# Relational GAT layer: ordering of the tensor engine's accesses to the shared `rel_CH` PSUM bank in the pipelined period body

A Trainium2 kernel in raw Bass, reviewed for correctness before it was run.

## The reference

~~~python
import numpy as np
import jax
import jax.numpy as jnp
def _softmax(x, axis=-1):
    return jax.nn.softmax(x, axis=axis)
def _gelu(x):
    return jax.nn.gelu(x, approximate=True)
def _silu(x):
    return jax.nn.silu(x)
def _sigmoid(x):
    return jax.nn.sigmoid(x)
def _layernorm(x, axis=-1, eps=1e-05):
    m = jnp.mean(x, axis=axis, keepdims=True)
    v = jnp.var(x, axis=axis, keepdims=True)
    return (x - m) / jnp.sqrt(v + eps)
def _scatter_add(tgt, idx, src, axis=0):
    return tgt.at[idx].add(src)
def _segment_sum(src, seg, n):
    return jax.ops.segment_sum(src, seg, n)
kernel_name = 'mk_gnn_ffn_d2_gnn_r16_51acbf'
def setup_inputs(seed: int=0):
    np.random.seed(seed)
    _w = jnp.asarray
    def _rec_inputs():
        import jax
        import jax.numpy as jnp
        _gk = jax.random.key(seed)
        x = -0.0002117 + 1 * jax.random.normal(jax.random.fold_in(_gk, 1), (6250, 256), jnp.float32)
        src = jax.random.randint(jax.random.fold_in(_gk, 2), (100000,), 0, 6250, jnp.int32)
        dst = jax.random.randint(jax.random.fold_in(_gk, 3), (100000,), 0, 6250, jnp.int32)
        _o = jnp.argsort(dst, stable=True)
        src = src[_o]
        dst = dst[_o]
        edge_attr_8 = -0.00019784 + 0.999804 * jax.random.normal(jax.random.fold_in(_gk, 12), (100000, 8), jnp.float32)
        edge_type_8 = jax.random.randint(jax.random.fold_in(_gk, 14), (100000,), 0, 8, jnp.int32)
        return (x, src, dst, edge_attr_8, edge_type_8)
    x, src, dst, edge_attr_8, edge_type_8 = _rec_inputs()
    def _L0_gnn_setup():
        import jax, jax.numpy as jnp
        import numpy as np
        N = 6250
        E = 50000
        FEAT = 256
        HEADS = 8
        HEAD_DIM = FEAT // HEADS
        SCALING = HEAD_DIM ** (-0.5)
        key = jax.random.key(seed)
        ks = jax.random.split(key, 8)
        w_scale = (2.0 / (FEAT + FEAT)) ** 0.5
        return {'nfeat': jax.random.normal(ks[0], (N, FEAT), dtype=jnp.float32), 'attn_bias': jax.random.normal(ks[1], (E, HEADS), dtype=jnp.float32), 'Wq': jax.random.normal(ks[2], (FEAT, FEAT), dtype=jnp.float32) * w_scale, 'Wk': jax.random.normal(ks[3], (FEAT, FEAT), dtype=jnp.float32) * w_scale, 'Wv': jax.random.normal(ks[4], (FEAT, FEAT), dtype=jnp.float32) * w_scale, 'Wo': jax.random.normal(ks[5], (FEAT, FEAT), dtype=jnp.float32) * w_scale, 'src': jax.random.randint(ks[6], (E,), 0, N, dtype=jnp.int32), 'dst': jax.random.randint(ks[7], (E,), 0, N, dtype=jnp.int32)}
    _L0_gnn_all = _L0_gnn_setup()
    _L0_gnn_in = {k: v for k, v in _L0_gnn_all.items() if k in ('Wq', 'Wk', 'Wv', 'Wo')}
    del _L0_gnn_all
    def _L0_ffn_setup():
        import jax, jax.numpy as jnp
        import numpy as np
        C = 256
        HID = 1024
        E = 8
        TEMP = 1.0
        key = jax.random.key(seed)
        ks = jax.random.split(key, 7)
        x = jax.random.normal(ks[0], (8, 1024, C), dtype=jnp.float32)
        W1 = jax.random.normal(ks[1], (C, HID), dtype=jnp.float32) * 0.02
        b1 = jnp.zeros((HID,), dtype=jnp.float32)
        Wg = jax.random.normal(ks[2], (HID, E), dtype=jnp.float32) * 0.02
        bg = jnp.zeros((E,), dtype=jnp.float32)
        Wd = jax.random.normal(ks[3], (E, HID, C), dtype=jnp.float32) * 0.02
        bd = jnp.zeros((E, C), dtype=jnp.float32)
        return {'x': x, 'W1': W1, 'b1': b1, 'Wg': Wg, 'bg': bg, 'Wd': Wd, 'bd': bd}
    _L0_ffn_all = _L0_ffn_setup()
    _L0_ffn_in = {k: v for k, v in _L0_ffn_all.items() if k in ('W1', 'b1', 'Wg', 'bg', 'Wd', 'bd')}
    del _L0_ffn_all
    def _L1_gnn_setup():
        import jax, jax.numpy as jnp
        import numpy as np
        N, E, R, H, D = (1875, 18750, 8, 8, 32)
        IN_F = 256
        NEG_SLOPE = 0.2
        key = jax.random.key(seed)
        k = jax.random.split(key, 6)
        x = jax.random.normal(k[0], (N, IN_F), dtype=jnp.float32)
        W = jax.random.normal(k[1], (R, H * D, IN_F), dtype=jnp.float32) * 0.05
        attn_src = jax.random.normal(k[2], (H, D), dtype=jnp.float32) * 0.1
        attn_dst = jax.random.normal(k[3], (H, D), dtype=jnp.float32) * 0.1
        edge_index = jax.random.randint(k[4], (2, E), 0, N, dtype=jnp.int64) if jax.config.read('jax_enable_x64') else jax.random.randint(k[4], (2, E), 0, N, dtype=jnp.int32)
        edge_type = jax.random.randint(k[5], (E,), 0, R, dtype=edge_index.dtype)
        return dict(x=x, W=W, attn_src=attn_src, attn_dst=attn_dst, edge_index=edge_index, edge_type=edge_type)
    _L1_gnn_all = _L1_gnn_setup()
    _L1_gnn_in = {k: v for k, v in _L1_gnn_all.items() if k in ('W', 'attn_src', 'attn_dst')}
    del _L1_gnn_all
    def _L1_ffn_setup():
        import jax, jax.numpy as jnp
        import numpy as np
        NUM_EXPERTS = 8
        TOP_K = 2
        B, S, D = (8, 512, 256)
        def _moe(tokens, router_w, w1, b1, w2, b2):
            N = tokens.shape[0]
            E = router_w.shape[0]
            logits = tokens.astype(jnp.float32) @ router_w.astype(jnp.float32).T
            probs = jax.nn.softmax(logits, axis=-1)
            rw, re = jax.lax.top_k(probs, TOP_K)
            if TOP_K > 1:
                rw = rw / jnp.maximum(rw.sum(-1, keepdims=True), 1e-12)
            rw = rw.astype(tokens.dtype)
            combine = jnp.zeros((N, E), tokens.dtype).at[jnp.arange(N)[:, None], re].set(rw)
            out = tokens
            for e in range(E):
                h = jax.nn.gelu(tokens @ w1[e] + b1[e], approximate=False)
                y = h @ w2[e] + b2[e]
                out = out + combine[:, e:e + 1] * y
            return out
        key = jax.random.key(seed)
        ks = jax.random.split(key, 4)
        scale = 1.0 / np.sqrt(D).astype(np.float32)
        return {'input_embeddings': jax.random.normal(ks[0], (B, S, D), jnp.float32), 'router_w': jax.random.normal(ks[1], (NUM_EXPERTS, D), jnp.float32) * scale, 'w1': jax.random.normal(ks[2], (NUM_EXPERTS, D, D), jnp.float32) * scale, 'b1': jnp.zeros((NUM_EXPERTS, D), jnp.float32), 'w2': jax.random.normal(ks[3], (NUM_EXPERTS, D, D), jnp.float32) * scale, 'b2': jnp.zeros((NUM_EXPERTS, D), jnp.float32)}
    _L1_ffn_all = _L1_ffn_setup()
    _L1_ffn_in = {k: v for k, v in _L1_ffn_all.items() if k in ('router_w', 'w1', 'b1', 'w2', 'b2')}
    del _L1_ffn_all
    return {'x': x, 'src': src, 'dst': dst, 'edge_attr_8': edge_attr_8, 'edge_type_8': edge_type_8, 'L0_gnn_Wq': _L0_gnn_in['Wq'], 'L0_gnn_Wk': _L0_gnn_in['Wk'], 'L0_gnn_Wv': _L0_gnn_in['Wv'], 'L0_gnn_Wo': _L0_gnn_in['Wo'], 'L0_ffn_W1': _L0_ffn_in['W1'], 'L0_ffn_b1': _L0_ffn_in['b1'], 'L0_ffn_Wg': _L0_ffn_in['Wg'], 'L0_ffn_bg': _L0_ffn_in['bg'], 'L0_ffn_Wd': _L0_ffn_in['Wd'], 'L0_ffn_bd': _L0_ffn_in['bd'], 'L1_gnn_W': _L1_gnn_in['W'], 'L1_gnn_attn_src': _L1_gnn_in['attn_src'], 'L1_gnn_attn_dst': _L1_gnn_in['attn_dst'], 'L1_ffn_router_w': _L1_ffn_in['router_w'], 'L1_ffn_w1': _L1_ffn_in['w1'], 'L1_ffn_b1': _L1_ffn_in['b1'], 'L1_ffn_w2': _L1_ffn_in['w2'], 'L1_ffn_b2': _L1_ffn_in['b2']}
def reference(x, src, dst, edge_attr_8, edge_type_8, L0_gnn_Wq, L0_gnn_Wk, L0_gnn_Wv, L0_gnn_Wo, L0_ffn_W1, L0_ffn_b1, L0_ffn_Wg, L0_ffn_bg, L0_ffn_Wd, L0_ffn_bd, L1_gnn_W, L1_gnn_attn_src, L1_gnn_attn_dst, L1_ffn_router_w, L1_ffn_w1, L1_ffn_b1, L1_ffn_w2, L1_ffn_b2):
    import jax
    import jax.numpy as jnp
    def _L0_gnn_ref(nfeat, attn_bias, Wq, Wk, Wv, Wo, src, dst):
        import jax, jax.numpy as jnp
        import numpy as np
        N = 6250
        E = 50000
        FEAT = 256
        HEADS = 8
        HEAD_DIM = FEAT // HEADS
        SCALING = HEAD_DIM ** (-0.5)
        n = nfeat.shape[0]
        q = (nfeat @ Wq.T).reshape(n, HEADS, HEAD_DIM) / SCALING
        k = (nfeat @ Wk.T).reshape(n, HEADS, HEAD_DIM)
        v = (nfeat @ Wv.T).reshape(n, HEADS, HEAD_DIM)
        attn = jnp.einsum('ehd,ehd->eh', k[src], q[dst])
        attn = attn + attn_bias
        m = jax.ops.segment_max(attn, dst, num_segments=n)
        a = jnp.exp(attn - m[dst])
        s = jax.ops.segment_sum(a, dst, num_segments=n)
        a = a / s[dst]
        out = jax.ops.segment_sum(v[src] * a[:, :, None], dst, num_segments=n)
        return out.reshape(n, FEAT) @ Wo.T
    def _L0_ffn_ref(x, W1, b1, Wg, bg, Wd, bd):
        import jax, jax.numpy as jnp
        import numpy as np
        C = 256
        HID = 1024
        E = 8
        TEMP = 1.0
        orig_shape = x.shape
        xf = x.reshape(-1, orig_shape[-1])
        H = jax.nn.gelu(xf @ W1 + b1, approximate=False)
        probs = jax.nn.softmax((H @ Wg + bg) / TEMP, axis=-1)
        assign = jnp.argmax(probs, axis=-1)
        out = jnp.zeros_like(xf)
        for e in range(Wd.shape[0]):
            y = H @ Wd[e] + bd[e]
            sel = (assign == e)[:, None]
            out = out + jnp.where(sel, probs[:, e:e + 1] * y, 0.0)
        return out.reshape(orig_shape)
    def _L1_gnn_ref(x, W, attn_src, attn_dst, edge_index, edge_type):
        import jax, jax.numpy as jnp
        import numpy as np
        N, E, R, H, D = (1875, 18750, 8, 8, 32)
        IN_F = 256
        NEG_SLOPE = 0.2
        n = x.shape[0]
        r = W.shape[0]
        h, d = attn_src.shape
        h_all = jnp.einsum('nf,rof->rno', x, W).reshape(r, n, h, d)
        src, dst = (edge_index[0], edge_index[1])
        h_src = h_all[edge_type, src]
        h_dst = h_all[edge_type, dst]
        scores = jnp.einsum('ehd,hd->eh', h_src, attn_src) + jnp.einsum('ehd,hd->eh', h_dst, attn_dst)
        scores = jnp.where(scores > 0, scores, NEG_SLOPE * scores)
        amax = jnp.maximum(jax.ops.segment_max(scores, dst, num_segments=n), 0.0)
        w = jnp.exp(scores - amax[dst])
        denom = jax.ops.segment_sum(w, dst, num_segments=n) + 1e-12
        w = w / denom[dst]
        msg = h_src * w[..., None]
        out = jax.ops.segment_sum(msg, dst, num_segments=n)
        return out.reshape(n, h * d)
    def _L1_ffn_ref(input_embeddings, router_w, w1, b1, w2, b2):
        import jax, jax.numpy as jnp
        import numpy as np
        NUM_EXPERTS = 8
        TOP_K = 2
        B, S, D = (8, 512, 256)
        def _moe(tokens, router_w, w1, b1, w2, b2):
            N = tokens.shape[0]
            E = router_w.shape[0]
            logits = tokens.astype(jnp.float32) @ router_w.astype(jnp.float32).T
            probs = jax.nn.softmax(logits, axis=-1)
            rw, re = jax.lax.top_k(probs, TOP_K)
            if TOP_K > 1:
                rw = rw / jnp.maximum(rw.sum(-1, keepdims=True), 1e-12)
            rw = rw.astype(tokens.dtype)
            combine = jnp.zeros((N, E), tokens.dtype).at[jnp.arange(N)[:, None], re].set(rw)
            out = tokens
            for e in range(E):
                h = jax.nn.gelu(tokens @ w1[e] + b1[e], approximate=False)
                y = h @ w2[e] + b2[e]
                out = out + combine[:, e:e + 1] * y
            return out
        b, s, d = input_embeddings.shape
        tokens = input_embeddings.reshape(b * s, d)
        return _moe(tokens, router_w, w1, b1, w2, b2).reshape(b, s, d)
    edge_index = jnp.stack([src, dst])
    x = x + _L0_gnn_ref(_layernorm(x, axis=-1), edge_attr_8, L0_gnn_Wq, L0_gnn_Wk, L0_gnn_Wv, L0_gnn_Wo, src, dst)
    x = x + _L0_ffn_ref(_layernorm(x, axis=-1)[None], L0_ffn_W1, L0_ffn_b1, L0_ffn_Wg, L0_ffn_bg, L0_ffn_Wd, L0_ffn_bd)[0]
    x = x + _L1_gnn_ref(_layernorm(x, axis=-1), L1_gnn_W, L1_gnn_attn_src, L1_gnn_attn_dst, edge_index, edge_type_8)
    x = x + _L1_ffn_ref(_layernorm(x, axis=-1)[None], L1_ffn_router_w, L1_ffn_w1, L1_ffn_b1, L1_ffn_w2, L1_ffn_b2)[0]
    return x
_drawn_inputs = setup_inputs
def setup_inputs(seed=0):
    import zlib
    import numpy as np
    out = dict(_drawn_inputs(seed))
    spreads = {'L0_ffn_b1': (0.0, 0.457),
     'L0_ffn_bg': (0.0, 0.376),
     'L0_ffn_bd': (0.0, 0.426),
     'L1_ffn_b1': (0.0, 0.376),
     'L1_ffn_b2': (0.0, 0.1)}
    factors = {'L0_ffn_Wg': 2.697, 'L0_ffn_Wd': 2.888}
    for name, (base, spread) in spreads.items():
        noise = np.random.default_rng([zlib.crc32(name.encode()), seed]).standard_normal(out[name].shape)
        drawn = base * np.exp(spread * noise) if base else spread * noise
        out[name] = jnp.asarray(drawn.astype(out[name].dtype))
    for name, factor in factors.items():
        out[name] = (out[name] * factor).astype(out[name].dtype)
    return out
~~~

## The kernel before

This version failed with a data race:

~~~text
PsumBankConflict: PSUM bank conflict (core 0): PE WRITE(rel_CH) and the earlier DVE READ(rel_CH) both use PSUM bank 4, partitions 0-31, and nothing orders them: the earlier instruction is DVE instruction #5277 and engine PE is only synchronized with DVE instructions through #5273. Two engines may not access one 2048-byte PSUM bank within the same 32-partition quadrant at the same time, reads included and whether or not their bytes overlap (here partitions 0-0 on DVE and 0-127 on PE): the bank is one single-ported RAM per partition and the hardware does not arbitrate. On trn2 the NEFF runs to completion and NRT reports TRAINIUM_NC_ERROR_TYPE_PSUM_COLLISION (NRT_EXEC_COMPLETED_WITH_ERR, code 1004), a colliding read can return corrupted data and a colliding Activation or DVE write is mostly dropped; measured for every pairing of a PE write, an Activation read or write and a DVE read or write in one block, clean across quadrants and across banks. Order the two with a semaphore wait, or put them on different banks. (neuron-cc's scheduler fences such pairs, in a pass concourse does not run; Tile serializes the accesses to each PSUM bank.)
[cut]
~~~

Parts that the change does not touch are left out, as marked.

~~~python
from contextlib import ExitStack
import concourse.bass as bass
from concourse import mybir
ALU = mybir.AluOpType
ACT = mybir.ActivationFunctionType
AX = mybir.AxisListType
F32 = mybir.dt.float32
BF16 = mybir.dt.bfloat16
I32 = mybir.dt.int32
U32 = mybir.dt.uint32
P = 128
N, FEAT, HEADS = 6250, 256, 8
DH = FEAT // HEADS
E = 100000
RELS = 8
EXPERTS = 8
HID = 1024
BLOCKS = 50
NPAD = BLOCKS * P
LAST_BLOCK = (N - 1) // P
PAD_NODE = LAST_BLOCK * P + P - 1
TILES = -(-E // P)
TROWS = TILES + 1
IT = 16
CHUNKS = 16
STEPS = -(-(TILES + LAST_BLOCK) // IT) * IT
ITS = STEPS // IT
SPAD = STEPS + IT
CS = SPAD // CHUNKS
SGROUPS = -(-SPAD // P)
CLEN = CS * P
assert CS * CHUNKS == SPAD
BIG = 1e30
SORTED = (NPAD + EXPERTS * (P - 1)) // P
SORTED += SORTED % 2
PACK = 64
assert BLOCKS <= PACK and PACK ** 4 <= 2 ** 24
QSCALE = float(DH) ** 0.5
LN_EPS = 1e-5
NUMC = FEAT + HEADS
class Shared:
    pass
def new_sem(nc, m, name):
    m.phase_sems.append(nc.alloc_semaphore(name=name))
# ... lines 45 to 60 left out
def constants(nc, m):
    with ExitStack() as ctx:
        s = sems(nc, m, "const", "raw pool link")
        tmp = ctx.enter_context(nc.sbuf_tensor("const_i", [P, 128], I32))
        hm = ctx.enter_context(nc.sbuf_tensor("const_h", [P, 16], I32))
        hf = ctx.enter_context(nc.sbuf_tensor("const_hf", [P, 16], F32))
# ... lines 67 to 89 left out
def merge_path(nc, m, d):
    with ExitStack() as ctx:
        s = sems(nc, m, "path", "load pool link rows psb jt jtc jout g0 g1 g2 gt gc sent end")
        sb = lambda n, sh, dt: ctx.enter_context(nc.sbuf_tensor(f"path_{n}", sh, dt))
# ... lines 94 to 112 left out
        pend = ctx.enter_context(nc.psum_tensor("path_pend", [P, 2, 512], F32))
        pjt = ctx.enter_context(nc.psum_tensor("path_pjt", [SGROUPS, P], F32))
# ... lines 115 to 193 left out
        pt = [ctx2.enter_context(nc.psum_tensor(f"turn_p{i}", [P, 512], F32)) for i in range(4)]
        typf = ctx2.enter_context(nc.sbuf_tensor("turn_typ", [P, SGROUPS * P], F32))
        srcf = ctx2.enter_context(nc.sbuf_tensor("turn_src", [P, SGROUPS * P], F32))
        dstf = ctx2.enter_context(nc.sbuf_tensor("turn_dst", [P, SGROUPS * P], F32))
# ... lines 198 to 223 left out
def segment_starts(nc, m, d):
    with ExitStack() as ctx:
        s = sems(nc, m, "starts", "load link")
        ids = ctx.enter_context(nc.sbuf_tensor("starts_ids", [P, CLEN + 2], I32))
        edge = ctx.enter_context(nc.sbuf_tensor("starts_edge", [1, 3, CHUNKS], I32))
        edgef = ctx.enter_context(nc.sbuf_tensor("starts_edgef", [1, 2, CHUNKS], F32))
# ... lines 230 to 259 left out
def edge_bias(nc, m, d, S):
    with ExitStack() as ctx:
        s = sems(nc, m, "bias", "pool load link tsel g0 g1 tp tc")
        rows = ctx.enter_context(nc.sbuf_tensor("bias_rows", [P, 2, P * HEADS], F32))
        pt = [ctx.enter_context(nc.psum_tensor(f"bias_p{i}", [P, 4, P], F32)) for i in range(4)]
# ... lines 265 to 296 left out
def shared(nc, ctx, m):
    sb = lambda n, sh, dt: ctx.enter_context(nc.sbuf_tensor(n, sh, dt))
    m.phase_sems = []
    m.passed = ctx.enter_context(nc.semaphore("passed"))
# ... lines 301 to 319 left out
def scores_attention(nc, m, d, S):
    PAIRS = IT // 2
    with ExitStack() as ctx:
        s = sems(nc, m, "dot", "staged pair_used masks turned turned_sb q_rows summed added")
        k_in = [new_sem(nc, m, f"dot_k_in{i}") for i in range(8)]
        sb = lambda nm, sh, dt: ctx.enter_context(nc.sbuf_tensor(f"dot_{nm}", sh, dt))
        K = sb("K", [P, 8, FEAT], F32)
        stage = sb("stage", [P, IT], I32)
        OH = sb("OH", [P, IT, P], BF16)
        OHT = sb("OHT", [P, IT, P], F32)
        prod = sb("prod", [P, 2, 2 * FEAT], F32)
        ST = sb("ST", [P, IT * HEADS], F32)
        TP = [ctx.enter_context(nc.psum_tensor(f"dot_TP{i}", [P, 1024], BF16)) for i in range(2)]
        QP = [ctx.enter_context(nc.psum_tensor(f"dot_QP{i}", [P, 2 * FEAT], F32)) for i in range(4)]
# ... lines 334 to 424 left out
def segment_softmax(nc, m, S, floor, name):
    with ExitStack() as ctx:
        s = sems(nc, m, name, "turned copied dve pe rows neg exp back back_copied")
        sb = lambda nm, sh, dt: ctx.enter_context(nc.sbuf_tensor(f"{name}_{nm}", sh, dt))
        SC = sb("SC", [P, CLEN], F32)
        M = sb("M", [P, CLEN], F32)
        row = sb("row", [1, 2, P + 1], F32)
        col = sb("col", [P, 2], F32)
        pt = [ctx.enter_context(nc.psum_tensor(f"{name}_p{i}", [P, 512], F32)) for i in range(4)]
        pr = ctx.enter_context(nc.psum_tensor(f"{name}_pr", [1, P], F32))
        pc = ctx.enter_context(nc.psum_tensor(f"{name}_pc", [P, 1], F32))
        Sv = S[:, :].rearrange("p (hc g) -> p g hc", g=CS)
        QUADS = -(-CS // 4)
# ... lines 438 to 511 left out
def aggregate(nc, m, S, table, idx, name):
    LEAD = 4
    PAIRS = IT // 2
    with ExitStack() as ctx:
        s = sems(nc, m, name, "staged masks weighted weights cleared sums added")
        v_in = [new_sem(nc, m, f"{name}_v_in{i}") for i in range(IT)]
        sb = lambda nm, sh, dt: ctx.enter_context(nc.sbuf_tensor(f"{name}_{nm}", sh, dt))
        V = sb("V", [P, IT, FEAT], F32)
        stage = sb("stage", [P, IT], I32)
        OH = sb("OH", [P, IT, P], F32)
        U = sb("U", [P, IT, NUMC], F32)
        AP_ = [ctx.enter_context(nc.psum_tensor(f"{name}_AP{i}", [P, 512], F32)) for i in range(2)]
        SP = [ctx.enter_context(nc.psum_tensor(f"{name}_SP{i}", [P, 512], F32)) for i in range(4)]
# ... lines 525 to 651 left out
def norm_front(nc, m, ctx, name, tiles, banks=2):
    f = Shared()
    f.s = sems(nc, m, name, "stats mv eps rstd normed turned yT")
    sb = lambda nm, sh, dt: ctx.enter_context(nc.sbuf_tensor(f"{name}_{nm}", sh, dt))
# ... lines 656 to 660 left out
    T = [ctx.enter_context(nc.psum_tensor(f"{name}_T{i}", [P, 512], F32)) for i in range(banks)]
# ... lines 662 to 690 left out
def project_attention(nc, m, d):
    with ExitStack() as ctx:
# ... lines 693 to 695 left out
        sb = lambda nm, sh, dt: ctx.enter_context(nc.sbuf_tensor(f"qkv_{nm}", sh, dt))
        f = norm_front(nc, m, ctx, "qkv", BLOCKS)
        W = sb("W", [P, 2, 3 * FEAT], F32)
        X = sb("X", [P, 2, FEAT], F32)
        KV = sb("KV", [P, 2, 2 * FEAT], F32)
        Q = [ctx.enter_context(nc.psum_tensor(f"qkv_Q{i}", [P, 512], F32)) for i in range(2)]
        KVP = [ctx.enter_context(nc.psum_tensor(f"qkv_KV{i}", [P, 512], F32)) for i in range(2)]
        LEAD = 5
# ... lines 704 to 778 left out
def attend_and_route(nc, m, d):
    KC = HID // P
    with ExitStack() as ctx:
# ... lines 782 to 785 left out
        sb = lambda nm, sh, dt: ctx.enter_context(nc.sbuf_tensor(f"gate_{nm}", sh, dt))
# ... lines 787 to 793 left out
        X = sb("X", [P, 2, FEAT], F32)
        O = sb("O", [P, 2, FEAT], F32)
        OT = sb("OT", [P, 2, FEAT], F32)
        HT = sb("HT", [P, 2, HID], F32)
        r = sb("r", [P, 2, HEADS], F32)
        TO = ctx.enter_context(nc.psum_tensor("gate_TO", [P, 512], F32))
        OUT = ctx.enter_context(nc.psum_tensor("gate_OUT", [P, 512], F32))
        LG = ctx.enter_context(nc.psum_tensor("gate_LG", [P, 512], F32))
        HB = [ctx.enter_context(nc.psum_tensor(f"gate_HB{i}", [P, 512], F32)) for i in range(2)]
        LOADS = 7
        LEAD = 6
# ... lines 805 to 920 left out
def hidden_features(pe, s, yT, W1, HB, turned, t):
    KC = HID // P
# ... lines 923 to 931 left out
def sort_by_expert(nc, m, d):
    BE = BLOCKS * EXPERTS
    with ExitStack() as ctx:
        s = sems(nc, m, "sort", "link shifted powed pidx counted chosen")
        sb = lambda nm, sh, dt: ctx.enter_context(nc.sbuf_tensor(f"sort_{nm}", sh, dt))
# ... lines 937 to 956 left out
        WITHIN = ctx.enter_context(nc.psum_tensor("sort_within", [P, 512], F32))
        TOTAL = ctx.enter_context(nc.psum_tensor("sort_total", [P, 512], F32))
# ... lines 959 to 1021 left out
def scatter_rows(nc, m, d):
    SLOTS = 5
    ROUNDS = BLOCKS // SLOTS
    assert ROUNDS * SLOTS == BLOCKS
    with ExitStack() as ctx:
# ... lines 1027 to 1029 left out
        Y = ctx.enter_context(nc.sbuf_tensor("scatter_Y", [P, SLOTS, FEAT], F32))
        to = ctx.enter_context(nc.sbuf_tensor("scatter_to", [P, SLOTS], I32))
# ... lines 1032 to 1067 left out
def expert_of_sorted(nc, m, d):
    KC = HID // P
    with ExitStack() as ctx:
# ... lines 1071 to 1073 left out
        sb = lambda nm, sh, dt: ctx.enter_context(nc.sbuf_tensor(f"exp_{nm}", sh, dt))
# ... lines 1075 to 1078 left out
        Y = sb("Y", [P, 2, FEAT], F32)
        YT = sb("YT", [P, 2, FEAT], F32)
        HT = sb("HT", [P, 2, HID], F32)
        R = sb("R", [P, 2, FEAT], F32)
        T = [ctx.enter_context(nc.psum_tensor(f"exp_T{i}", [P, 512], F32)) for i in range(2)]
        HB = [ctx.enter_context(nc.psum_tensor(f"exp_HB{i}", [P, 512], F32)) for i in range(2)]
        RB = [ctx.enter_context(nc.psum_tensor(f"exp_RB{i}", [P, 512], F32)) for i in range(2)]
        LOADS = 4 + KC
        LEAD = 4
# ... lines 1088 to 1163 left out
def project_relations(nc, m, d):
    RH = RELS * HEADS
    COLS = RELS * FEAT + 2 * RH
    with ExitStack() as ctx:
# ... lines 1168 to 1172 left out
        sb = lambda nm, sh, dt: ctx.enter_context(nc.sbuf_tensor(f"pr_{nm}", sh, dt))
        f = norm_front(nc, m, ctx, "pr", BLOCKS)
        WX = sb("WX", [P, 2, COLS], F32)
        WN = sb("WN", [P, 2, RELS * FEAT], F32)
        a = sb("a", [P, 4], F32)
        AB = sb("AB", [P, 2, 2 * HEADS], F32)
        R = sb("R", [P, 2, FEAT], F32)
        row_of = sb("row_of", [P, 2], I32)
        H = sb("H", [P, 2, RELS * NUMC], F32)
        HP = [ctx.enter_context(nc.psum_tensor(f"pr_H{i}", [P, 512], F32)) for i in range(4)]
        SP_ = [ctx.enter_context(nc.psum_tensor(f"pr_S{i}", [P, 512], F32)) for i in range(2)]
# ... lines 1184 to 1187 left out
        LEAD = 7
# ... lines 1189 to 1307 left out
def run_tables(nc, m, d):
    with ExitStack() as ctx:
        s = sems(nc, m, "runs", "load ne scaled turned copied out step last")
        sb = lambda nm, sh, dt: ctx.enter_context(nc.sbuf_tensor(f"runs_{nm}", sh, dt))
# ... lines 1312 to 1317 left out
        pl = ctx.enter_context(nc.psum_tensor("runs_pl", [2 * SGROUPS, P], F32))
# ... lines 1319 to 1374 left out
    for k in range(periods - 3, periods):
        body(k, k % 3, k // 3)
def landed(turn, back):
    return turn + (1 if back else 0)
def relational_layer(nc, m, d):
    RH = RELS * HEADS
    NEG_SLOPE = 0.2
    FLOOR = 0.0
    G = ITS
    PERIODS = G + 2
    RING = 3
    PAIRS = IT // 2
    QUADS = IT // 4
    SUMS = 3
    LEAD = 3
    with ExitStack() as ctx:
        s = sems(nc, m, "rel", "staged masks turned turned_sb q_rows q_used reduced scored st sg_turned scan rows row_sums rows_l "
                 "cols most neg exp w_turned w_copied rows_f fac_in fac_out fac_less factor rescaled rescale weighted sums added cleared")
        v_in = [new_sem(nc, m, f"rel_v_in{i}") for i in range(RING)]
        runs_in = [new_sem(nc, m, f"rel_runs_in{i}") for i in range(RING)]
        sb = lambda nm, sh, dt: ctx.enter_context(nc.sbuf_tensor(f"rel_{nm}", sh, dt))
        V = sb("V", [P, RING * IT, NUMC], F32)
        stage = sb("stage", [P, RING * IT], I32)
        OH = sb("OH", [P, RING * IT, P], F32)
        OHT = sb("OHT", [P, IT, P], F32)
        prod = sb("prod", [P, 8 * RH], F32)
        ST = sb("ST", [P, IT * HEADS], F32)
        S1 = sb("S1", [P, IT * HEADS], F32)
        SG = sb("SG", [P, HEADS * IT], F32)
        A = sb("A", [P, P], F32)
        B = sb("B", [P, P], F32)
        EX = sb("EX", [P, P], F32)
        runs = sb("runs", [P, RING, 3 * P], F32)
        lw = sb("lw", [1, RING, HEADS * IT + 1], F32)
        lb = sb("lb", [1, RING, HEADS, IT], F32)
        carry = sb("carry", [1, HEADS, IT], F32)
        ahead = sb("ahead", [1, HEADS * IT], F32)
        back = sb("back", [1, HEADS * IT + 1], F32)
        fac = sb("fac", [1, 4, HEADS], F32)
        FAC = sb("FAC", [P, HEADS], F32)
        TP = [ctx.enter_context(nc.psum_tensor(f"rel_TP{i}", [P, 512], F32)) for i in range(2)]
        QP = [ctx.enter_context(nc.psum_tensor(f"rel_QP{i}", [P, 8 * RH], F32)) for i in range(2)]
        CH = ctx.enter_context(nc.psum_tensor("rel_CH", [P, 512], F32))
        SP = [ctx.enter_context(nc.psum_tensor(f"rel_SP{i}", [P, 512], F32)) for i in range(SUMS)]
        T, W = CH[:, 0:P], CH[:, P:2 * P]
        row_f, row_l = CH[0:1, 2 * P:3 * P], CH[0:1, 3 * P:4 * P]
        col_f, col_l, pfac = CH[:, P:P + 1], CH[:, P + 1:P + 2], CH[:, 2 * P:2 * P + HEADS]
        steps_heads = lambda a: a.rearrange("p (s h) -> p s h", h=HEADS)
        def blk_of(packed, u):
            return nc.s_assert_within((packed[u // 4] >> (6 * (u % 4))) & (PACK - 1), 0, LAST_BLOCK,
                                      skip_runtime_bounds_check_because="each is a step's block number")
        def blocks_of(g, engine):
            return nc.values_load_multi_w_load_instructions(m.jquad[0:1, bass.ds(g * QUADS, QUADS)], engines=[engine],
                                                            min_val=0, max_val=PACK ** 4 - 1)[1]
        with nc.Block() as block:
            @block.sync
            def _(sp):
                def body(k, i, turn):
                    if has(k, G):
                        need(sp, s["rows_f"], (k - RING + 1) * 3)
                        hold(sp, m)
                        for h in range(HEADS):
                            sp.dma_start(runs[h * IT:(h + 1) * IT, i, :], d["runs"][bass.ds(k * IT, IT), :]).then_inc(runs_in[i], 16)
                        line = lambda j: d["links"][j * SGROUPS:(j + 1) * SGROUPS, :].rearrange("k p -> (k p)")[
                            bass.ds(k * IT, IT)].rearrange("(o s) -> o s", o=1)
                        for h in range(HEADS):
                            links = IT if h == HEADS - 1 else IT - 1
                            sp.dma_start(lw[0:1, i, h * IT + 1:h * IT + 1 + links], line(0)[:, 0:links]).then_inc(runs_in[i], 16)
                            sp.dma_start(lb[0:1, i, h, 0:IT - 1], line(1)[:, 0:IT - 1]).then_inc(runs_in[i], 16)
                sp.wait_ge(s["cleared"], 1)
                thirds(sp, body, PERIODS)
            @block.gpsimd
            def _(pool):
                def body(k, i, turn):
                    if has(k, G):
                        pool.wait_ge(s["staged"], k + 1)
                        for u in range(IT):
                            if u % 2 == 0:
                                need(pool, s["sums"], (k - RING) * IT + (u + 2))
                                hold(pool, m)
                            pool.indirect_dma_start(out=V[:, i * IT + u, :], out_offset=None, in_=d["h_tab"][:, :],
                                                    in_offset=bass.IndirectOffsetOnAxis(ap=stage[:, i * IT + u:i * IT + u + 1], axis=0)
                                                    ).then_inc(v_in[i], 16)
                thirds(pool, body, PERIODS)
            @block.scalar
            def _(act):
                def restage(k, i):
                    if has(k, G):
                        act.copy(stage[:, i * IT:(i + 1) * IT], m.idx_rel[:, bass.ds(k * IT, IT)]).then_inc(s["staged"], 1)
                def to_sbuf(k, q):
                    if has(k, G):
                        need(act, s["q_rows"], (k - 1) * QUADS + (q + 1))
                        act.wait_ge(s["turned"], k * QUADS + (q + 1))
                        act.copy(OHT[:, 4 * q:4 * q + 4, :].rearrange("p a b -> p (a b)"), TP[q % 2][:, :]).then_inc(s["turned_sb"], 1)
                def body(k, i, turn):
                    g, j = k - 1, (i + 2) % 3
                    to_sbuf(k, 0)
                    if has(g, G):
                        act.wait_ge(v_in[j], landed(turn, j != 2) * (16 * IT))
                    restage(k + 2, j)
                    to_sbuf(k, 1)
                    to_sbuf(k, 2)
                    to_sbuf(k, 3)
                    if has(g, G):
                        act.wait_ge(s["neg"], g + 1)
                        act.activation(EX[:, :], B[:, :], ACT.Exp, scale=-1.0).then_inc(s["exp"], 1)
                        act.wait_ge(s["fac_in"], g + 1)
                        act.activation(fac[0:1, 2, :], fac[0:1, 1, :], ACT.Exp, scale=-1.0).then_inc(s["fac_out"], 1)
                        act.wait_ge(s["w_turned"], g + 1)
                        act.copy(V[:, j * IT:(j + 1) * IT, FEAT:NUMC], W.rearrange("p (h s) -> p s h", s=IT)).then_inc(s["w_copied"], 1)
                        act.wait_ge(s["factor"], g + 1)
                        act.copy(FAC[:, :], pfac).then_inc(s["rescaled"], 1)
                for n in range(2):
                    restage(n, n)
                thirds(act, body, PERIODS)
            @block.tensor
            def _(pe):
                def turn_masks(k, i, q):
                    if has(k, G):
                        pe.wait_ge(s["masks"], k * QUADS + (q + 1))
                        need(pe, s["turned_sb"], k * QUADS + (q - 1))
                        for n in range(4):
                            mm = pe.transpose(TP[q % 2][:, n * P:(n + 1) * P], OH[:, i * IT + 4 * q + n, :], m.ident[:, :])
                        mm.then_inc(s["turned"], 1)
                def dst_rows(k, packed, q):
                    if has(k, G):
                        pe.wait_ge(s["turned_sb"], k * QUADS + (q + 1))
                        if q % 2 == 0:
                            need(pe, s["q_used"], (k - 1) * 2 + (q // 2 + 1))
                        for u in range(4 * q, 4 * q + 4):
                            mm = pe.matmul(QP[q // 2][:, (u % 8) * RH:(u % 8 + 1) * RH], OHT[:, u, :],
                                           m.sd[:, bass.ds(blk_of(packed, u) * RH, RH)], start=True, stop=True)
                        mm.then_inc(s["q_rows"], 1)
                def sum_pair(c, j, v):
                    if has(c, G):
                        pe.wait_ge(s["weighted"], c * PAIRS + (v + 1))
                        for u in (2 * v, 2 * v + 1):
                            need(pe, s["added"], c * IT + (u + 1 - SUMS))
                            pe.matmul(SP[u % SUMS][:, 0:NUMC], OH[:, j * IT + u, :], V[:, j * IT + u, :],
                                      start=True, stop=True).then_inc(s["sums"], 1)
                def body(k, i, turn):
                    g, j = k - 1, (i + 2) % 3
                    c, n = k - 2, (i + 1) % 3
                    packed = blocks_of(k, mybir.EngineType.PE) if has(k, G) else None
                    sum_pair(c, n, 0)
                    if has(g, G):
                        pe.wait_ge(s["scored"], g + 1)
                        need(pe, s["rescaled"], g)
                        pe.transpose(T, SG[:, :], m.ident[:, :]).then_inc(s["sg_turned"], 1)
                    turn_masks(k, i, 0)
                    sum_pair(c, n, 1)
                    turn_masks(k, i, 1)
                    sum_pair(c, n, 2)
                    if has(g, G):
                        pe.wait_ge(s["scan"], 2 * g + 2)
                        pe.transpose(row_f, A[:, 0:1], m.ident[:, :])
                        pe.transpose(row_l, A[:, P - 1:P], m.ident[:, :]).then_inc(s["rows"], 1)
                    turn_masks(k, i, 2)
                    sum_pair(c, n, 3)
                    turn_masks(k, i, 3)
                    sum_pair(c, n, 4)
                    if has(g, G):
                        pe.wait_ge(s["row_sums"], 2 * g + 2)
                        hold(pe, m)
                        pe.transpose(col_f, ahead[0:1, :], m.ident[0:1, 0:1])
                        pe.transpose(col_l, back[0:1, 1:HEADS * IT + 1], m.ident[0:1, 0:1]).then_inc(s["cols"], 1)
                    dst_rows(k, packed, 0)
                    sum_pair(c, n, 5)
                    dst_rows(k, packed, 1)
                    if has(g, G):
                        pe.wait_ge(s["exp"], g + 1)
                        pe.transpose(W, EX[:, :], m.ident[:, :]).then_inc(s["w_turned"], 1)
                    sum_pair(c, n, 6)
                    dst_rows(k, packed, 2)
                    if has(g, G):
                        pe.wait_ge(s["fac_less"], g + 1)
                        pe.wait_ge(s["w_copied"], g + 1)
                        pe.matmul(pfac, OH[0:1, j * IT, :], fac[0:1, 3, :], start=True, stop=True).then_inc(s["factor"], 1)
                    sum_pair(c, n, 7)
                    dst_rows(k, packed, 3)
                thirds(pe, body, PERIODS)
            @block.vector
            def _(dve):
                def masks(k, i, q):
                    if has(k, G):
                        need(dve, s["sums"], (k - RING) * IT + (4 * q + 4))
                        at = i * IT + 4 * q
                        dve.tensor_tensor(OH[:, at:at + 4, :], m.iota_f[:, :].unsqueeze(1).to_broadcast([P, 4, P]),
                                          m.dst_in[:, bass.ds(k * IT + 4 * q, 4)].unsqueeze(2).to_broadcast([P, 4, P]),
                                          ALU.is_equal).then_inc(s["masks"], 1)
                def dst_scores(k, h):
                    if has(k, G):
                        dve.wait_ge(s["q_rows"], k * QUADS + (2 * h + 2))
                        need(dve, s["reduced"], k * 2 + h)
                        rel = m.relmask[:, bass.ds(k * (IT * RELS) + h * RH, RH)].rearrange("p (a r) -> p a r", r=RELS)
                        dve.tensor_tensor(prod[:, :].rearrange("p (a h r) -> p a h r", h=HEADS, r=RELS),
                                          QP[h][:, :].rearrange("p (a h r) -> p a h r", h=HEADS, r=RELS),
                                          rel.unsqueeze(2).to_broadcast([P, 8, HEADS, RELS]), ALU.mult).then_inc(s["q_used"], 1)
                        dve.wait_ge(s["q_used"], k * 2 + (h + 1))
                        dve.tensor_reduce(ST[:, h * RH:(h + 1) * RH], prod[:, :].rearrange("p (c r) -> p c r", r=RELS),
                                          AX.X, ALU.add).then_inc(s["reduced"], 1)
                def add(c, packed, u):
                    if has(c, G):
                        dve.wait_ge(s["sums"], c * IT + (u + 1))
                        need(dve, s["added"], c * IT + u)
                        acc = m.node[:, bass.ds(blk_of(packed, u) * NUMC, NUMC)]
                        dve.tensor_tensor(acc, acc, SP[u % SUMS][:, 0:NUMC], ALU.add).then_inc(s["added"], 1)
                def weigh(c, j, v):
                    if has(c, G) and v < PAIRS:
                        at = j * IT + 2 * v
                        rows = V[:, at:at + 2, 0:FEAT].rearrange("p s (a b) -> p s a b", b=DH)
                        dve.tensor_tensor(rows, rows, V[:, at:at + 2, FEAT:NUMC].unsqueeze(3).to_broadcast([P, 2, HEADS, DH]),
                                          ALU.mult).then_inc(s["weighted"], 1)
                def rescale(c, packed):
                    if has(c, G):
                        dve.wait_ge(s["rescaled"], c + 1)
                        need(dve, s["added"], c * IT)
                        first = blk_of(packed, 0) * NUMC
                        acc = m.node[:, bass.ds(first, FEAT)].rearrange("p (h c) -> p h c", c=DH)
                        dve.scalar_tensor_tensor(acc, FAC[:, :].unsqueeze(2).to_broadcast([P, HEADS, DH]), 1.0, acc, ALU.add, ALU.mult
                                                 ).then_inc(s["rescale"], 1)
                        den = m.node[:, bass.ds(first + FEAT, HEADS)]
                        dve.scalar_tensor_tensor(den, FAC[:, :], 1.0, den, ALU.add, ALU.mult).then_inc(s["rescale"], 1)
                def score(g, j, turn):
                    if has(g, G):
                        dve.wait_ge(v_in[j], landed(turn, j != 2) * (16 * IT))
                        dve.wait_ge(s["st"], g + 1)
                        dve.tensor_tensor(steps_heads(S1[:, :]), steps_heads(ST[:, :]), V[:, j * IT:(j + 1) * IT, FEAT:NUMC],
                                          ALU.add).then_inc(s["rows_l"], 1)
                        dve.wait_ge(s["rows_l"], 2 * g + 1)
                        dve.scalar_tensor_tensor(SG[:, :].rearrange("p (h s) -> p s h", s=IT), steps_heads(S1[:, :]),
                                                 NEG_SLOPE, steps_heads(S1[:, :]), ALU.mult, ALU.max).then_inc(s["scored"], 1)
                def scan_rows(g, j, turn):
                    if has(g, G):
                        dve.wait_ge(runs_in[j], landed(turn, j != 2) * (16 * 3 * HEADS))
                        dve.wait_ge(s["sg_turned"], g + 1)
                        dve.tensor_tensor_scan(A[:, :], runs[:, j, 0:P], T, -BIG, ALU.add, ALU.max).then_inc(s["scan"], 1)
                        dve.wait_ge(s["scan"], 2 * g + 1)
                        dve.tensor_tensor_scan(A[:, ::-1], runs[:, j, P:0:-1], A[:, ::-1], -BIG, ALU.add, ALU.max).then_inc(s["scan"], 1)
                def chain_rows(g, j):
                    if has(g, G):
                        dve.wait_ge(s["rows"], g + 1)
                        dve.tensor_copy(carry[0:1, :, 1:IT], row_l.rearrange("p (h s) -> p h s", s=IT)[:, :, 0:IT - 1]).then_inc(s["rows_l"], 1)
                        dve.tensor_tensor_scan(back[0:1, HEADS * IT - 1::-1], lb[0:1, j, :, :].rearrange("p h s -> p (h s)")[:, ::-1],
                                               row_f[:, ::-1], -BIG, ALU.add, ALU.max).then_inc(s["row_sums"], 1)
                        dve.wait_ge(s["rows_l"], 2 * g + 2)
                        dve.tensor_tensor_scan(ahead[0:1, :], lw[0:1, j, 0:HEADS * IT],
                                               carry[0:1, :, :].rearrange("p h s -> p (h s)"), -BIG, ALU.add, ALU.max).then_inc(s["row_sums"], 1)
                def maxima(g, j):
                    if has(g, G):
                        dve.wait_ge(s["cols"], g + 1)
                        dve.scalar_tensor_tensor(B[:, :], runs[:, j, P:2 * P], col_f, A[:, :], ALU.add, ALU.max).then_inc(s["most"], 1)
                        dve.wait_ge(s["most"], 2 * g + 1)
                        dve.scalar_tensor_tensor(B[:, :], runs[:, j, 2 * P:3 * P], col_l, B[:, :], ALU.add, ALU.max).then_inc(s["most"], 1)
                        dve.wait_ge(s["most"], 2 * g + 2)
                        dve.scalar_tensor_tensor(B[:, :], B[:, :], FLOOR, T, ALU.max, ALU.subtract).then_inc(s["neg"], 1)
                        old = carry[0:1, :, 0]
                        link = LoopLink(dve, s["rows_f"], g, 3)
                        dve.wait_ge(s["row_sums"], 2 * g + 2)
                        link(dve.scalar_tensor_tensor(fac[0:1, 0, :], back[0:1, 0:HEADS * IT:IT], runs[0:1, j, 0:1], old, ALU.add, ALU.max))
                        link(dve.tensor_scalar(fac[0:1, 1, :], old, FLOOR, None, ALU.max))
                        dve.scalar_tensor_tensor(fac[0:1, 1, :], fac[0:1, 0, :], FLOOR, fac[0:1, 1, :], ALU.max, ALU.subtract).then_inc(s["fac_in"], 1)
                        link(dve.scalar_tensor_tensor(old, ahead[0:1, IT - 1::IT], lw[0:1, j, HEADS * IT:HEADS * IT + 1],
                                                      row_l[:, IT - 1::IT], ALU.add, ALU.max))
                def factor(g):
                    if has(g, G):
                        dve.wait_ge(s["fac_out"], g + 1)
                        dve.tensor_scalar(fac[0:1, 3, :], fac[0:1, 2, :], -1.0, None, ALU.add).then_inc(s["fac_less"], 1)
                def outside(k):
                    if has(k, G):
                        dve.wait_ge(s["reduced"], 2 * k + 2)
                        dve.tensor_tensor(steps_heads(ST[:, :]), steps_heads(ST[:, :]),
                                          m.outside[:, bass.ds(k * IT, IT)].unsqueeze(2).to_broadcast([P, IT, HEADS]),
                                          ALU.add).then_inc(s["st"], 1)
                dve.memset(lw[0:1, :, 0:HEADS * IT:IT], -BIG)
                dve.memset(lb[0:1, :, :, IT - 1:IT], -BIG)
                dve.memset(carry[0:1, :, 0:1], -BIG)
                dve.memset(back[0:1, HEADS * IT:HEADS * IT + 1], -BIG)
                dve.memset(m.node[:, :], 0.0).then_inc(s["cleared"], 1)
                dve.wait_ge(s["cleared"], 1)
                def body(k, i, turn):
                    g, j = k - 1, (i + 2) % 3
                    c, n = k - 2, (i + 1) % 3
                    dst_scores(g, 1)
                    packed = blocks_of(c, mybir.EngineType.DVE) if has(c, G) else None
                    outside(g)
                    score(g, j, turn)
                    rescale(c, packed)
                    masks(k, i, 0)
                    if has(c, G):
                        dve.wait_ge(s["rescale"], 2 * c + 2)
                    for v in range(PAIRS):
                        if v == PAIRS - 1:
                            weigh(g, j, 0)
                            weigh(g, j, 1)
                        add(c, packed, 2 * v)
                        add(c, packed, 2 * v + 1)
                        weigh(c, n, v + LEAD)
                        if v == 0:
                            masks(k, i, 1)
                            scan_rows(g, j, turn)
                        if v == 1:
                            masks(k, i, 2)
                        if v == 2:
                            masks(k, i, 3)
                            chain_rows(g, j)
                        if v == 4:
                            maxima(g, j)
                        if v == 5:
                            factor(g)
                        if v == 6:
                            dst_scores(k, 0)
                            if has(g, G):
                                dve.wait_ge(s["w_copied"], g + 1)
                    weigh(g, j, 2)
                thirds(dve, body, PERIODS)
def feed_forward_top2(nc, m, d):
    PAIRS = EXPERTS // 2
    CH = 2 * EXPERTS
    ROUTE, MIX, SUMS = 16, EXPERTS + 1, 3
    with ExitStack() as ctx:
        s = sems(nc, m, "moe", "w summed x3 based logits route powed c_turned cT bias_out hidden gelu experts mixed stored")
        x_in = [new_sem(nc, m, f"moe_x_in{i}") for i in range(2)]
        sb = lambda nm, sh, dt: ctx.enter_context(nc.sbuf_tensor(f"moe_{nm}", sh, dt))
        f = norm_front(nc, m, ctx, "moe", BLOCKS, banks=1)
        Wr = sb("Wr", [P, 2, EXPERTS], F32)
        W1 = sb("W1", [P, 2, EXPERTS * FEAT], F32)
        b1 = sb("b1", [P, CH], F32)
        W2 = sb("W2", [P, 2, EXPERTS * FEAT], F32)
        b2 = sb("b2", [EXPERTS, FEAT], F32)
        X = sb("X", [P, 2, FEAT], F32)
        HT = sb("HT", [P, CH, P], F32)
        r = sb("r", [P, HEADS], F32)
        L = sb("L", [P, EXPERTS], F32)
        best = sb("best", [P, 8], F32)
        idx = sb("idx", [P, 8], U32)
        idx_f = sb("idx_f", [P, 8], F32)
        ex = sb("ex", [P, EXPERTS], F32)
        p = sb("p", [P, 4], F32)
        C = sb("C", [P, 2, EXPERTS], F32)
        C2 = sb("C2", [P, EXPERTS], F32)
        CT = sb("CT", [EXPERTS, P], F32)
        SMALL = ctx.enter_context(nc.psum_tensor("moe_SMALL", [P, 512], F32))
        bias_out, logits, c_turned = SMALL[:, 0:FEAT], SMALL[:, FEAT:FEAT + EXPERTS], SMALL[0:EXPERTS, 384:384 + P]
        HB = [ctx.enter_context(nc.psum_tensor(f"moe_HB{i}", [P, 512], F32)) for i in range(2)]
        YE = [ctx.enter_context(nc.psum_tensor(f"moe_YE{i}", [P, 512], F32)) for i in range(PAIRS)]
        node = lambda t, a=0, b=FEAT: m.node[:, bass.ds(t * NUMC + a, b - a)]
        LOADS = 8
        LEAD = 7
# ... lines 1724 to 1884 left out
def program(nc, d):
    with ExitStack() as ctx:
# ... lines 1887 to 1894 left out
        m.node = ctx.enter_context(nc.sbuf_tensor("node", [P, BLOCKS * NUMC], F32))
        with ExitStack() as layer:
            sb = lambda nm, sh, dt: layer.enter_context(nc.sbuf_tensor(nm, sh, dt))
            S = sb("S0", [P, SPAD * HEADS], F32)
# ... lines 1899 to 1913 left out
        with ExitStack() as routes:
            sb = lambda nm, sh, dt: routes.enter_context(nc.sbuf_tensor(nm, sh, dt))
# ... lines 1916 to 1935 left out
LAYOUT = {
# ... lines 1937 to 1956 left out
SCRATCH = {
# ... lines 1958 to 1971 left out
OUTS = {"out": ((NPAD, FEAT), F32)}
def kernel(**inputs):
# ... lines 1974 to 1992 left out
    dram = {k: nc.dram_tensor(f"in_{k}", a.shape, _mybir.dt.from_np(a.dtype), kind="ExternalInput").ap()
            for k, a in arrays.items()}
    for k, (shape, dt) in SCRATCH.items():
        dram[k] = nc.dram_tensor(k, shape, dt, kind="Internal").ap()
    for k, (shape, dt) in OUTS.items():
        dram[k] = nc.dram_tensor(k, shape, dt, kind="ExternalOutput").ap()
# ... lines 1999 to 2002 left out
~~~

## The change

The relational layer runs a three-deep software pipeline over groups of 16 steps. Five small PSUM results (`T`, the row pair, the column pair, `W` and `pfac`) share one bank, `CH`. The change makes the tensor engine wait until the vector engine has finished its carry update for the period before it transposes the softmax weights into that bank. It reuses `rows_f`, the counter that already tells the sync engine when a period's run tables are free.

~~~diff
--- before.py
+++ after.py
@@ -1541,8 +1541,9 @@
                     dst_rows(k, packed, 0)
                     sum_pair(c, n, 5)
                     dst_rows(k, packed, 1)
                     if has(g, G):
+                        pe.wait_ge(s["rows_f"], 3 * g + 3)
                         pe.wait_ge(s["exp"], g + 1)
                         pe.transpose(W, EX[:, :], m.ident[:, :]).then_inc(s["w_turned"], 1)
                     sum_pair(c, n, 6)
                     dst_rows(k, packed, 2)
~~~

## The check

The check is the build for the chip, then a run in the instruction-level simulator with its race detector on. The run must end, and the outputs must be finite and agree with the reference within bounds. The ways it can end:

A. it passes
B. a data race: two accesses to the same memory (SBUF, PSUM or DRAM) that nothing orders, a PSUM bank conflict among them
C. a semaphore race: a wait that different increments can meet, or an increment or clear that is not ordered with a wait and can change what the wait sees
D. deadlock or hang: instructions wait on each other for ever, whether the build finds the cycle, the simulator stops, or the run times out
E. NaN or inf turns up in an output or on the way
F. wrong values: finite, but they differ from the reference by more than the check allows
G. a read of memory that was never written or still holds another tile's data, or an access out of bounds
H. the build refuses the kernel: no space, an operand or instruction that the hardware rules do not allow, or a check of the builder such as low-precision accumulation
I. the chip stops the program with an error

## The review, before the run

**The reported conflict.** It involves a DVE read of `CH` on partition 0 and a PE write on 128 partitions, four DVE instructions past the last one PE had synchronised with. In `maxima`, the op that increments `neg` is followed by two linked ops, the `fac_in` op, and the linked update of `old`. That last op reads `row_l[:, IT - 1::IT]` in `CH` and is exactly the fourth. PE's `transpose(W, ...)` waited only on `exp`, which ACT raises after `neg`. The Trainium skill's PSUM page says two engines may not touch one bank and quadrant together, even at disjoint columns, so this was a real hole.

**Count of the new wait.** `LoopLink(dve, s["rows_f"], g, 3)` is called three times per period, and the `row_l` read is the third call. After period g the counter is 3g+3, the value PE now waits for. The sync engine's `need(sp, s["rows_f"], (k - RING + 1) * 3)` assumes the same three per period. Only DVE increments the counter, so no other increment can satisfy the wait.

**Deadlock.**
- DVE reaches `maxima` at v == 4, after adds 0 to 9, which need `sum_pair` 0 to 4, and after `cols`. PE issues all of these before the new wait.
- PE's `sum_pair(c, n, 5)` needs `added` c·16+9, which add 8 supplies at v == 4, before `maxima`.
- The linked ops need only `row_sums` 2g+2 and DVE's own counter, nothing from `W` onward.
- ACT does `exp`, then `fac_out`, then waits for `w_turned`. DVE's `factor` needs only `fac_out`. No cycle appears.

**The other accesses to `CH`, in order.**
- `T` write: waits `scored` g+1, a DVE op later than all of last period's reads, and `rescaled` g, which covers ACT's read of `pfac`.
- Row writes: wait `scan` 2g+2, after DVE's scan of `T`.
- Column writes: wait `row_sums` 2g+2, after the reads of `row_l` and `row_f`.
- Reads of `col_f`, `col_l` and `T` in `maxima`: follow `cols`. The next PE write is `W`, now behind both `exp` and `rows_f`.
- ACT's copy of `W`: follows `w_turned`, so it is also ordered behind the DVE carry read.
- `pfac` write: waits `fac_less`, a later DVE op, and `w_copied`.

No unordered pair remains on this bank.

**Other PSUM.** TP, QP, CH and SP take 2+2+1+3 = 8 banks. `TP` is guarded by `turned` and `turned_sb`. `QP` is guarded by `q_rows` and `q_used`, checked at even q because each half is consumed only after its second quad. `SP` is guarded by `added` at c·16+u−2.

**SBUF rings.**
- `V`, `stage` and `OH` have three slots. Gathers and masks wait on `sums` of period k−3.
- ACT restages only after `v_in` of the slot's last gather. `landed(turn, j != 2)` is right for all three residues.
- `runs`, `lw` and `lb` are reloaded only after the third link of k−3, which contains the last read of `lw`.
- `B` and `EX` are protected by `w_copied` and `w_turned`. `fac` and `FAC` are protected by `fac_out`, `factor` and `rescaled`.
- `m.node` is guarded by `added` before the rescale and by `rescale` 2c+2 before the adds.

**Weighted counts.** Pairs 0 to 2 are issued in period c+1 and pairs 3 to 7 at v = 0 to 4 of period c+2. They stay in order, eight per period, matching `c * PAIRS + (v + 1)`.

**Trips.** PERIODS is 54 with G = 52. The new wait sits under the same `has(g, G)` as the instruction it guards. The form `3 * g + 3` resembles `2 * g + 2`, already used on PE.

**Numerics.** The change adds only ordering. The running maximum looks consistent: `fac` becomes exp(old − new) − 1 for a continuing segment and 0 otherwise. The additive −1e30 masks stay far inside fp32.

**Least trusted.** The earlier run stopped at this conflict, so later rescale and accumulate periods and the final feed-forward have not been shown to pass. `feed_forward_top2` shares one bank among three results, and its body is not visible. `LoopLink` itself is also left out, though its count is corroborated by the sync engine's wait.

Chances: A 0.80, B 0.07, C 0.02, D 0.03, E 0.01, F 0.04, G 0.01, H 0.01, I 0.01.

Forecast: A

## The result

The version failed with a data race.

~~~text
PsumBankConflict: PSUM bank conflict (core 0): DVE READ(rel_SP0) and the earlier PE WRITE(rel_SP0) both use PSUM bank 5, partitions 0-31, and nothing orders them: the earlier instruction is PE instruction #6834 and engine DVE is only synchronized with PE instructions through #6829. Two engines may not access one 2048-byte PSUM bank within the same 32-partition quadrant at the same time, reads included and whether or not their bytes overlap (here partitions 0-127 on PE and 0-127 on DVE): the bank is one single-ported RAM per partition and the hardware does not arbitrate. On trn2 the NEFF runs to completion and NRT reports TRAINIUM_NC_ERROR_TYPE_PSUM_COLLISION (NRT_EXEC_COMPLETED_WITH_ERR, code 1004), a colliding read can return corrupted data and a colliding Activation or DVE write is mostly dropped; measured for every pairing of a PE write, an Activation read or write and a DVE read or write in one block, clean across quadrants and across banks. Order the two with a semaphore wait, or put them on different banks. (neuron-cc's scheduler fences such pairs, in a pass concourse does not run; Tile serializes the accesses to each PSUM bank.)
Prior Instruction I-9815 :  PE Matmult wait:S[rel_added]>=R[PE_tmp_9812] out=[dt.float32@rel_SP0_set:[[512, 128], [1, 264]]] in=[dt.float32@rel_V_set+4224:[[12672, 128], [1, 264]], dt.float32@rel_OH_set+2048:[[6144, 128], [1, 128]]] start_tensor_calc=True stop_tensor_calc=True tile_size=(128, 128) tile_position=(0, 0)  update:S[rel_sums]++1
Current Instruction I-11615 : DVE TensorTensor out=[dt.float32@node_set:R[DVE_tmp_11624][[13200, 128], [1, 264]]] in=[dt.float32@node_set:R[DVE_tmp_11624][[13200, 128], [1, 264]], dt.float32@rel_SP0_set:[[512, 128], [1, 264]]] op=AluOpType.add  update:S[rel_added]++1
~~~

## The repair

A later version passed the same check. Against the failing version:

~~~diff
--- before.py
+++ after.py
@@ -1380,18 +1380,19 @@
     RH = RELS * HEADS
     NEG_SLOPE = 0.2
     FLOOR = 0.0
     G = ITS
     PERIODS = G + 2
     RING = 3
     PAIRS = IT // 2
     QUADS = IT // 4
     SUMS = 3
+    assert SUMS == RING and IT % SUMS == 1
     LEAD = 3
     with ExitStack() as ctx:
         s = sems(nc, m, "rel", "staged masks turned turned_sb q_rows q_used reduced scored st sg_turned scan rows row_sums rows_l "
                  "cols most neg exp w_turned w_copied rows_f fac_in fac_out fac_less factor rescaled rescale weighted sums added cleared")
         v_in = [new_sem(nc, m, f"rel_v_in{i}") for i in range(RING)]
         runs_in = [new_sem(nc, m, f"rel_runs_in{i}") for i in range(RING)]
         sb = lambda nm, sh, dt: ctx.enter_context(nc.sbuf_tensor(f"rel_{nm}", sh, dt))
         V = sb("V", [P, RING * IT, NUMC], F32)
         stage = sb("stage", [P, RING * IT], I32)
@@ -1504,19 +1505,19 @@
                         for u in range(4 * q, 4 * q + 4):
                             mm = pe.matmul(QP[q // 2][:, (u % 8) * RH:(u % 8 + 1) * RH], OHT[:, u, :],
                                            m.sd[:, bass.ds(blk_of(packed, u) * RH, RH)], start=True, stop=True)
                         mm.then_inc(s["q_rows"], 1)
                 def sum_pair(c, j, v):
                     if has(c, G):
                         pe.wait_ge(s["weighted"], c * PAIRS + (v + 1))
                         for u in (2 * v, 2 * v + 1):
                             need(pe, s["added"], c * IT + (u + 1 - SUMS))
-                            pe.matmul(SP[u % SUMS][:, 0:NUMC], OH[:, j * IT + u, :], V[:, j * IT + u, :],
+                            pe.matmul(SP[(j + u) % SUMS][:, 0:NUMC], OH[:, j * IT + u, :], V[:, j * IT + u, :],
                                       start=True, stop=True).then_inc(s["sums"], 1)
                 def body(k, i, turn):
                     g, j = k - 1, (i + 2) % 3
                     c, n = k - 2, (i + 1) % 3
                     packed = blocks_of(k, mybir.EngineType.PE) if has(k, G) else None
                     sum_pair(c, n, 0)
                     if has(g, G):
                         pe.wait_ge(s["scored"], g + 1)
                         need(pe, s["rescaled"], g)
@@ -1568,24 +1569,24 @@
                         dve.wait_ge(s["q_rows"], k * QUADS + (2 * h + 2))
                         need(dve, s["reduced"], k * 2 + h)
                         rel = m.relmask[:, bass.ds(k * (IT * RELS) + h * RH, RH)].rearrange("p (a r) -> p a r", r=RELS)
                         dve.tensor_tensor(prod[:, :].rearrange("p (a h r) -> p a h r", h=HEADS, r=RELS),
                                           QP[h][:, :].rearrange("p (a h r) -> p a h r", h=HEADS, r=RELS),
                                           rel.unsqueeze(2).to_broadcast([P, 8, HEADS, RELS]), ALU.mult).then_inc(s["q_used"], 1)
                         dve.wait_ge(s["q_used"], k * 2 + (h + 1))
                         dve.tensor_reduce(ST[:, h * RH:(h + 1) * RH], prod[:, :].rearrange("p (c r) -> p c r", r=RELS),
                                           AX.X, ALU.add).then_inc(s["reduced"], 1)
-                def add(c, packed, u):
+                def add(c, j, packed, u):
                     if has(c, G):
                         dve.wait_ge(s["sums"], c * IT + (u + 1))
                         need(dve, s["added"], c * IT + u)
                         acc = m.node[:, bass.ds(blk_of(packed, u) * NUMC, NUMC)]
-                        dve.tensor_tensor(acc, acc, SP[u % SUMS][:, 0:NUMC], ALU.add).then_inc(s["added"], 1)
+                        dve.tensor_tensor(acc, acc, SP[(j + u) % SUMS][:, 0:NUMC], ALU.add).then_inc(s["added"], 1)
                 def weigh(c, j, v):
                     if has(c, G) and v < PAIRS:
                         at = j * IT + 2 * v
                         rows = V[:, at:at + 2, 0:FEAT].rearrange("p s (a b) -> p s a b", b=DH)
                         dve.tensor_tensor(rows, rows, V[:, at:at + 2, FEAT:NUMC].unsqueeze(3).to_broadcast([P, 2, HEADS, DH]),
                                           ALU.mult).then_inc(s["weighted"], 1)
                 def rescale(c, packed):
                     if has(c, G):
                         dve.wait_ge(s["rescaled"], c + 1)
@@ -1662,20 +1663,20 @@
                     score(g, j, turn)
                     rescale(c, packed)
                     masks(k, i, 0)
                     if has(c, G):
                         dve.wait_ge(s["rescale"], 2 * c + 2)
                     for v in range(PAIRS):
                         if v == PAIRS - 1:
                             weigh(g, j, 0)
                             weigh(g, j, 1)
-                        add(c, packed, 2 * v)
-                        add(c, packed, 2 * v + 1)
+                        add(c, n, packed, 2 * v)
+                        add(c, n, packed, 2 * v + 1)
                         weigh(c, n, v + LEAD)
                         if v == 0:
                             masks(k, i, 1)
                             scan_rows(g, j, turn)
                         if v == 1:
                             masks(k, i, 2)
                         if v == 2:
                             masks(k, i, 3)
                             chain_rows(g, j)
~~~

## Which parts matter

Each of these was run through the same check:

- only the part of the repair at lines 1389 to 1389 (from `LEAD = 3`) of the failing version: failed with a data race, as before
- only the part of the repair at lines 1513 to 1513 (from `pe.matmul(SP[u % SUMS][:, 0:NUMC], OH[:, j * IT + u, :], V[:, j * IT +`) of the failing version: failed with a data race ("PsumBankConflict: PSUM bank conflict (core 0): PE WRITE(rel_SP0) and the earlier DVE READ(rel_SP0) both use PSUM bank 5, partitions 0-31, and nothing orders them: the earlier instruction is DVE instruction #5342 and engine PE is only synchronized with DVE instructions through #5341. Two engines may not access one 2048-byte PSUM bank within the same 32-partition quadrant at the same time, reads included and whether or not their bytes overlap (here partitions 0-127 on DVE and 0-127 on PE): the bank is one single-ported RAM per partition and the hardware do")
- the repair without its part at lines 1389 to 1389 (from `LEAD = 3`) of the failing version: passed the check
- the repair without its part at lines 1513 to 1513 (from `pe.matmul(SP[u % SUMS][:, 0:NUMC], OH[:, j * IT + u, :], V[:, j * IT +`) of the failing version: failed with a data race, as before
- the repair without its part at lines 1582 to 1582 (from `dve.tensor_tensor(acc, acc, SP[u % SUMS][:, 0:NUMC], ALU.add).then_inc`) of the failing version: failed with a data race ("PsumBankConflict: PSUM bank conflict (core 0): PE WRITE(rel_SP0) and the earlier DVE READ(rel_SP0) both use PSUM bank 5, partitions 0-31, and nothing orders them: the earlier instruction is DVE instruction #5342 and engine PE is only synchronized with DVE instructions through #5341. Two engines may not access one 2048-byte PSUM bank within the same 32-partition quadrant at the same time, reads included and whether or not their bytes overlap (here partitions 0-127 on DVE and 0-127 on PE): the bank is one single-ported RAM per partition and the hardware do")

## Why

**The fault.** It is in the choice of sum bank, outside the changed line and already present in the version before. `SUMS = 3`, and both engines pick the bank from the step number inside one trip. PE writes `SP[u % SUMS]` in `sum_pair`; DVE reads `SP[u % SUMS]` in `add`. The guard on the PE write counts steps across trips: `need(pe, s["added"], c * IT + (u + 1 - SUMS))`. It is right only if the previous user of the bank lies at least three global steps back.

Inside a trip that holds. At a trip boundary it does not, because `IT` is 16 and 16 mod 3 is 1.
- Step 15 of trip c uses bank 15 % 3 = 0, and step 0 of trip c+1 uses bank 0 as well. They are adjacent global steps.
- The write for step 0 of trip c+1 waits for `added` ≥ 16(c+1) − 2 = 16c+14, so adds 0 to 13 of trip c are done. Add 15 is the one that still has to read SP0.
- Steps 1 and 2 are safe. Their banks were last read at steps 13 and 14, and they wait for 16c+15 and 16c+16.

The other wait does not help. `sum_pair` for pair 0 waits for `weighted` ≥ 8(c+1)+1. DVE raises that with `weigh(g, j, 0)` at `v == PAIRS - 1`, which stands before adds 14 and 15 in its program. So PE may overwrite SP0 while add 15 is pending.

**The message fits.** The PE matmul reads V at offset 4224 = 16·264 and OH at 2048 = 16·128. That is ring slot 1, step 0. The DVE add that can still be outstanding on SP0 at that point is step 15 of the trip before. Its wait on `sums` orders it behind PE's step-15 matmul. Between that matmul and the next step 0 stand the four matmuls of `dst_rows(k, packed, 3)`. This agrees with #6829 and #6834 if the numbers count only matmuls there.

**The repair.** Both engines now use `(j + u) % SUMS`, where j is the ring slot of the trip. The slot advances by one modulo 3 per trip, and 16c+u is congruent to c+u modulo 3, so the bank becomes the global step modulo 3. Steps 15 and 0 now use banks j and j+1. The previous user is always three steps back, which is what the unchanged `need` covers. This is a cure: the unordered pair no longer exists.

The runs decide which lines matter.
- The PE line and the DVE line are needed together. Without the PE line the run fails as before. Without the DVE line, or with the PE line alone, writer and reader name different banks and a new SP0 conflict appears.
- The `assert` line is not needed: the repair without it passed, and alone it changed nothing. It records the condition on which the formula rests.
- The new parameter of `add` and its two calls carry j to the DVE line. They were not run separately.

**The change under review.** The `rows_f` wait closed the reported conflict on `rel_CH`: this run no longer names it, and the repair keeps the line.

**Not settled.** Which trip first met the conflict is not shown. Neither is whether the new wait altered the timing, or whether the earlier version would have met the SP0 conflict had it run on. Tightening `need` at u = 0 so that it waits for add 15 would also order the pair by the same arithmetic (not run).

## On a chip

Harm is likely on a chip whenever the timing lets PE get ahead. By the Trainium skill's PSUM page, a PE write and a DVE read in one bank and quadrant at the same time raise a collision error, and the read mostly returns wrong data. Even without overlap in time, the code shows that a PE write landing first replaces the step-15 sum before it is added; how often that would happen is not shown.

## The review in hindsight

The step that failed is "`SP` is guarded by `added` at c·16+u−2." It took the guard's value as proof without asking which step last used the bank. The wait counts global steps, while the index `u % SUMS` restarts every trip. Putting in numbers at the boundary would have shown it: u = 15 and the next u = 0 both give bank 0, and the wait for u = 0 reaches only 16c+14, which leaves add 15 open.

The "Weighted counts" paragraph came close. It noted that pairs 0 to 2 are issued one period early, but not that `weigh(g, j, 0)` precedes adds 14 and 15, so `weighted` gives no cover either.

The analysis of `rel_CH` and of the new wait's count held: the conflict did not return, and the later passing version keeps the wait. The least trust went to the later rescale and accumulate periods, the feed-forward phase and `LoopLink`. The accumulate periods are where the conflict lay, but the review did not tie that doubt to the ring, and B received only 0.07, though the ring's write, read and guard lines were in view.

## What to carry to other kernels

When a ring of buffers is indexed by a step number that restarts each trip, check whether the trip length is a multiple of the ring size. If it is not, work out for each of the first steps of a trip which of the last steps of the trip before used the same buffer, because a wait of the form "n steps back" may then protect the wrong buffer. When a fix closes one reported race, re-derive the guards of the other shared banks too: the run stopped at the first conflict and says nothing of the rest. A bank formula has to change on the writer and the reader together; changing one side alone failed here.
